# A change to a kernel

A Trainium2 kernel in raw Bass. Each change is traced through the code before it is run; then its result is given, and at the end why.

## The inputs

The reference program's inputs, by name, type and shape:

~~~text
x: float32 [64, 128, 512]
ctx_2048: float32 [64, 128, 512]
mask_BxS2_bk0: bool [64, 128]
L0_ffn_G: float32 [512, 8]
L0_ffn_gate_w: float32 [8, 64, 512]
L0_ffn_up_w: float32 [8, 64, 512]
L0_ffn_down_w: float32 [8, 512, 64]
L0_ffn_lora_A: float32 [8, 16, 512]
L0_ffn_lora_B: float32 [8, 512, 16]
~~~

## The kernel

This version passes the check below. Parts that the changes do not touch are left out, as marked.

~~~python
from contextlib import ExitStack
import numpy as np
import concourse.bass as bass
from concourse import mybir
F32 = mybir.dt.float32
F32R = mybir.dt.float32r
BF16 = mybir.dt.bfloat16
I32 = mybir.dt.int32
U32 = mybir.dt.uint32
U8 = mybir.dt.uint8
ALU = mybir.AluOpType
ACT = mybir.ActivationFunctionType
AX = mybir.AxisListType
B, S, D = 64, 128, 512
P = 128
KD = D // P
E, FE, R = 8, 64, 16
TOK = B * S
EPS = 1e-5
BIG = 1e30
SCALE = 1.0 / np.sqrt(float(D))
TB = 4
NB = B // TB
EP = E - 1
REGION = TOK + 2 * P
PADS = [REGION * e + P for e in range(EP)]
FIRST = [at + P for at in PADS]
NOWHERE = EP * REGION
ROWS = NOWHERE + P
XW, SHIFT, RSTD, W1, ROW1, W2, ROW2, TOKEN = 520, 512, 513, 514, 515, 516, 517, 518
ZW = D + XW
NQ = TOK // P + EP - 1
GU = 2 * FE + R
WE = KD * GU
Q = FE // 2
KG = 3 * Q
assert 2 * R == Q
BA = 11
KA = TB * BA - (EP - 1)
COVER = TB * BA + 2 * EP
KEPT = 64
GB, EB = 4, 3
assert E <= 1 << EB
GROUPS = [range(at, min(at + GB, hi)) for lo, hi in ((0, KA), (KA, NQ)) for at in range(lo, hi, GB)]
EARLY_GROUPS = -(-KA // GB)
assert COVER <= NQ
GP = 32
SEG = 3 * E
SWEEP = B + 2
WARM = 44, 12
SUMS_AT = sorted([*range(TB * 2 + 3, B, TB), B - 6, B - 2])
assert len(SUMS_AT) == 2 * E
TICKS = 2 * NQ + 3
TALLY, EARLY_TABLE = TB * BA + 4, TB * BA + 10
RANKED, SHARED, PACE, TABLE, SKIP = 1, 5, 3, 27, 34
RX, RC, RE = 11, 6, 16
assert RC % 2 == 0
CG, CT = D, D + E
CW = CT + KD * (S + E)
RO, RS = 9, 12
RI = RO + RS
IDENT, BEFORE, BASE, ROW0, LAST0, IOTA, NEXT, PART, SIGN, LOW, IDS, STRIPS, PACK = np.cumsum(
    [0, P, P, 2 * E, 2 * E, 2 * E, E, SEG, 1, 1, 1, TB, 2 * E]).tolist()
NCONST = PACK + len(GROUPS)
def xattn_moe(nc, x, cc, mask, wg, dn, g, consts, out):
    with ExitStack() as stack:
        def sb_of(held, name, shape, dt=F32):
            return held.enter_context(nc.sbuf_tensor(name, [P] + shape, dt))
        def sb(name, shape, dt=F32):
            return sb_of(stack, name, shape, dt)
        def sem(name):
            return stack.enter_context(nc.semaphore(name))
        def bank(name):
            return stack.enter_context(nc.psum_tensor(name, [P, 512], F32))
        bank0, bank1, bank2, bank3 = (bank(f"bank{i}") for i in range(4))
        rd_ps = [stack.enter_context(nc.psum_tensor(f"rd{i}", [P, 1024], F32)) for i in range(2)]
        RD, RG = 256, 768
        xT_ps, sc_ps, pT_ps, rt_ps = bank0, bank1, bank2, bank3
        GMEAN, TABLES, OVER, PROD, STRIP = 128, (64, 256), 448, 0, 128
# ... lines 80 to 86 left out
        const_sb = sb("const_sb", [NCONST])
        ident = const_sb[:, IDENT:IDENT + P]
        before, after, ones, tile_of = sb("before", [P], BF16), sb("after", [P], BF16), sb("ones", [P], BF16), sb("tile_of", [B], BF16)
# ... lines 90 to 97 left out
        Z = 16
# ... lines 99 to 128 left out
        def rows_of(q):
            slot = q % RI
            return z_own[:, slot, :] if slot < RO else z_shared[:, slot - RO, :]
        x1_rows = nc.dram_tensor("x1_rows", (ROWS, XW), F32).ap()
        z_rows = nc.dram_tensor("z_rows", (ROWS, ZW), F32).ap()
        x_loaded = [sem(f"x_loaded{i}") for i in range(RX)]
        cc_loaded = [sem(f"cc_loaded{i}") for i in range(RC)]
        const_loaded, g_loaded, wg_loaded, dn_loaded, dn_hi_ready, dn_low_left, dn_ready = map(
            sem, ("const_loaded", "g_loaded", "wg_loaded", "dn_loaded", "dn_hi_ready", "dn_low_left", "dn_ready"))
        mask_loaded = sem("mask_loaded")
        set_up, ones_set, pad_set, before_ready = sem("set_up"), sem("ones_set"), sem("pad_set"), sem("before_ready")
        st1_done, mv1_ready, early_step, norm_step, xn_ready = map(sem, ("st1_done", "mv1_ready", "early_step", "norm_step", "xn_ready"))
        x_var_ready, x_scale_ready, x_norm_ready = map(sem, ("x_var_ready", "x_scale_ready", "x_norm_ready"))
        xT_done, xnT_ready, scores_done = map(sem, ("xT_done", "xnT_ready", "scores_done"))
        any_ready, valid_done, valid_ready, bias_ready = map(sem, ("any_ready", "valid_done", "valid_ready", "bias_ready"))
        masked_ready, prob_ready, rinv_ready = map(sem, ("masked_ready", "prob_ready", "rinv_ready"))
        pT_done, pT_ready, readout_done, x1_ready = map(sem, ("pT_done", "pT_ready", "readout_done", "x1_ready"))
        st2_done, mv2_ready = map(sem, ("st2_done", "mv2_ready"))
        avg_set, mean_done, mean_ready, g_centred = map(sem, ("avg_set", "mean_done", "mean_ready", "g_centred"))
        strips_done, strips_ready, prod_done, prod_ready, part_ready = map(
            sem, ("strips_done", "strips_ready", "prod_done", "prod_ready", "part_ready"))
        after_set = sem("after_set")
        top_ready, which_ready, pair_ready, gap_step, turn_step, lexp_ready, hot_ready = map(
            sem, ("top_ready", "which_ready", "pair_ready", "gap_step", "turn_step", "lexp_ready", "hot_ready"))
        lsum_ready, linv_ready, count_done, place_ready, row_ready, token_ready, weight_ready = map(
            sem, ("lsum_ready", "linv_ready", "count_done", "place_ready", "row_ready", "token_ready", "weight_ready"))
        x1_scattered = [sem(f"x1_scattered{i}") for i in range(RE // TB)]
        total_done, tab_set, tab_step, table_ready, tabT_done, tabT_ready = map(
            sem, ("total_done", "tab_set", "tab_step", "table_ready", "tabT_done", "tabT_ready"))
        lanes_done, skip_ready = sem("lanes_done"), sem("skip_ready")
        padded = [sem(f"padded{k}") for k in range(2)]
        row_loaded = [sem(f"row_loaded{i}") for i in range(RI)]
        row_left = [sem(f"row_left{i}") for i in range(RI)]
        h_ready, hT_done, hT_ready, gu_done, th_ready, t1_ready, gg_ready, ggT_done, hi_ready, lo_ready, again, y_done, z_ready = map(
            sem, ("h_ready", "hT_done", "hT_ready", "gu_done", "th_ready", "t1_ready", "gg_ready", "ggT_done", "hi_ready", "lo_ready",
                  "again", "y_done", "z_ready"))
        def dn_part(i):
            return (dn_a, dn_b)[i % 2][:, i // 2, 0:D]
        def left(q, ring):
            return 16 * (q // ring)
        def all_left(n, slot, ring):
            return 16 * len(range(slot, n, ring))
        early = [(0, 1), (1, 2), (2, TB), (TB, TB + 2), (TB + 2, 2 * TB)]
        def early_group(n):
            return next(i for i, (lo, hi) in enumerate(early) if n < hi)
        def read_ahead(t):
            return {0: [], 1: [4, 5], 2: [6, 7], 3: [8, 9]}.get(t, [t + 6] if t + 6 < B else [])
        def in_sweep(t, stage):
            return 0 <= t - stage < B
        def blocks_of(i):
            return ((0, KA), (KA, NQ))[i]
        def groups_of(i):
            return ((0, EARLY_GROUPS), (EARLY_GROUPS, len(GROUPS)))[i]
        def in_tick(t, stage):
            return t - stage if 0 <= t - stage < 2 * NQ else None
        block = stack.enter_context(nc.Block())
        @block.sync
        def _(sp):
            def load_x(n):
                if n >= RX:
                    sp.wait_ge(x1_ready, n - RX + 1)
                sp.dma_start(x_sb[:, n % RX, 0:D], x[n]).then_inc(x_loaded[n % RX], 16)
            def load_cc(n):
                if n >= RC:
                    sp.wait_ge(readout_done, n - RC + 1)
                sp.dma_start(cc_sb[:, n % RC, :], cc[n]).then_inc(cc_loaded[n % RC], 16)
            load_x(0)
            load_x(1)
# ... lines 197 to 210 left out
            load_cc(5)
            sp.wait_ge(pad_set, 2)
            for n in range(5, B):
                if n + 1 < B:
                    load_cc(n + 1)
                if n + 6 < B:
                    load_x(n + 6)
                if n % 6 == 1 and (n - 7) // 6 in range(E):
                    e = (n - 7) // 6
                    sp.dma_start(wg_sb[:, e, :], wg[:, e, :]).then_inc(wg_loaded, 16)
                if n % 6 == 4 and (n - 10) // 6 in range(E):
                    at = (PADS + [NOWHERE])[(n - 10) // 6]
                    sp.dma_start(x1_rows[at:at + P, :], pad[:, D:ZW]).then_inc(padded[0], 16)
                if n + 6 in SUMS_AT:
                    i = SUMS_AT.index(n + 6)
                    sp.dma_start(dn_part(i).bitcast(F32), dn[:, i % 2, i // 2, :]).then_inc(dn_loaded, 16)
            def load_block(q):
                k, at = divmod(q, NQ)
                first = sp.value_load(first_row[KEPT:KEPT + 1, k, at:at + 1], min_val=0, max_val=ROWS - P)
                if q >= RI:
                    sp.wait_ge(row_left[q % RI], left(q, RI))
                if k == 0:
                    sp.dma_start(rows_of(q)[:, D:ZW], x1_rows[bass.ds(first, P), :]).then_inc(row_loaded[q % RI], 16)
                else:
                    sp.dma_start(rows_of(q), z_rows[bass.ds(first, P), :]).then_inc(row_loaded[q % RI], 16)
            def scattered(batches):
                for i in range(RE // TB):
                    sp.wait_ge(x1_scattered[i], all_left(batches, i, RE // TB) * TB)
            def blocks_left(n):
                for i in range(RI):
                    sp.wait_ge(row_left[i], all_left(n, i, RI))
            sp.wait_ge(tabT_ready, 1)
            sp.wait_ge(padded[0], 16 * E)
            scattered(BA)
            for q in range(2 * NQ):
                if q == RO:
                    for row in PADS + [NOWHERE]:
                        sp.dma_start(z_rows[row:row + P, :], pad[:]).then_inc(padded[1], 16)
                    sp.wait_ge(x1_ready, B)
                    sp.wait_ge(dn_ready, 2 * E)
                if q == KA:
                    sp.wait_ge(tabT_ready, 2)
                    scattered(NB)
                if q == NQ:
                    blocks_left(COVER)
                    sp.wait_ge(padded[1], 16 * E)
                if q == NQ + KA:
                    blocks_left(NQ)
# ... lines 259 to 261 left out
        def _(pe):
            def turn_x(n):
                pe.wait_ge(xn_ready, n + 1)
                if n >= 1:
                    pe.wait_ge(xnT_ready, n)
                for k in range(KD):
                    mm = pe.transpose(xT_ps[:, k * P:(k + 1) * P], xn[:, n % 2, k * P:(k + 1) * P], ident)
                mm.then_inc(xT_done, 1)
            def by_feature(n, k, width):
                at = CT + k * (S + E)
                return cc_sb[:, n % RC, at:at + width]
# ... lines 273 to 301 left out
            def context_by_g(i):
                pe.wait_ge(strips_ready, i + 1)
                pe.matmul(rd_ps[0][:, PROD:PROD + 2 * E], g_parts[:], const_sb[:, STRIPS:STRIPS + 2 * E], start=True, stop=True).then_inc(prod_done, 1)
            def mean_g():
                pe.wait_ge(avg_set, 1)
                pe.wait_ge(g_loaded, 16)
                for k in range(KD):
                    mm = pe.matmul(pT_ps[:, GMEAN:GMEAN + E], avg[:], g_sb[:, k, :], start=(k == 0), stop=(k == KD - 1))
                mm.then_inc(mean_done, 1)
            def turn_prob(n):
                pe.wait_ge(prob_ready, n + 1)
                if n >= 1:
                    pe.wait_ge(pT_ready, n)
                pe.transpose(pT_ps[:, 0:S], prob[:, n % 2, :], ident).then_inc(pT_done, 1)
            def readout(n):
                pe.wait_ge(pT_ready, n + 1)
                pe.wait_ge(prod_ready, n // 2 + 1)
                if n >= 2:
                    pe.wait_ge(x1_ready, n - 1)
                pe.matmul(rd_ps[n % 2][:, RD:512], pT[:, n % 2, :], cc_sb[:, n % RC, 0:512 - RD], start=True, stop=True)
                pe.matmul(rd_ps[n % 2][:, 512:RG + E], pT[:, n % 2, :], cc_sb[:, n % RC, 512 - RD:CT], start=True, stop=True).then_inc(readout_done, 1)
            def add_rest(m):
                pe.wait_ge(place_ready, m + 1)
                if m == 0:
                    pe.wait_ge(after_set, 1)
                counted, chosen = rt_ps[:, 0:TB * 2 * E], hot[:, m % 2, :, :].rearrange("p b f -> p (b f)")
                mm = pe.matmul(counted, after[:], chosen, start=False, stop=False, skip_group_check=True)
                for ahead in range(1, TB):
                    mm = pe.matmul(counted[:, 0:(TB - ahead) * 2 * E], ones[:], chosen[:, ahead * 2 * E:], start=False, stop=(ahead == TB - 1), skip_group_check=True)
                return mm
# ... lines 332 to 347 left out
            def total(m):
                add_rest(m - 1).then_inc(total_done, 1)
            def turn_table(i):
                (lo, hi), (first, last) = blocks_of(i), groups_of(i)
                pe.wait_ge(table_ready, 2 * i + 2)
                for k in range(4):
                    what = const_sb[:, PACK + first:PACK + last] if k < 2 else ident[:, lo:hi]
                    at = TABLES[i] + (k * (last - first) if k < 2 else 2 * (last - first) + (k - 2) * (hi - lo))
                    mm = pe.matmul(rt_ps[:, at:at + what.shape[1]], table[:, k:k + 1].broadcast_to([P, P]), what, start=False, stop=True, skip_group_check=True)
                mm.then_inc(tabT_done, 1)
            def warm_up(n):
                for _ in range(n):
                    pe.matmul(rd_ps[1][:, 512:512 + P], ones[:], ones[:], start=True, stop=True)
# ... lines 361 to 386 left out
            def turn_h(q):
                if q < NQ:
                    pe.wait_ge(h_ready, q + 1)
                else:
                    pe.wait_ge(row_loaded[q % RI], 16 * (q // RI + 1))
                if q >= 2:
                    pe.wait_ge(hT_ready, q - 1)
                for k in range(KD):
                    mm = pe.transpose(hT_ps[q % 2][:, k * P:(k + 1) * P], rows_of(q)[:, k * P:(k + 1) * P], ident)
                mm.then_inc(hT_done, 1)
            word = {}
            def expert_at(q):
                k, at = divmod(q, NQ)
                g = next(i for i, group in enumerate(GROUPS) if at in group)
                if q == 0:
                    pe.wait_ge(tabT_ready, 1)
                if q == KA:
                    pe.wait_ge(tabT_ready, 2)
                if at == GROUPS[g].start:
                    word[0] = pe.value_load(packed[KEPT:KEPT + 1, k, g:g + 1], min_val=0, max_val=(1 << EB * GB) - 1)
                return pe.snap(word[0] // (1 << EB * (at - GROUPS[g].start)) % (1 << EB) * WE, min_val=0, max_val=(E - 1) * WE)
            def gate_up(q, at):
                pe.wait_ge(hT_ready, q + 1)
                if q >= 2:
                    pe.wait_ge(gg_ready, q - 1)
                for k in range(KD):
                    mm = pe.matmul(gu_ps[q % 2][:, 0:GU], hT[:, q % 2, k, :], wg_flat[:, bass.ds(at + k * GU, GU)], start=(k == 0), stop=(k == KD - 1))
                mm.then_inc(gu_done, 1)
            def turn_gated(q):
                pe.wait_ge(gg_ready, q + 1)
                if q >= 1:
                    pe.wait_ge(lo_ready, q)
                pe.transpose(gT_ps[0:KG, 0:P], gg[:, q % 2, :], ident).then_inc(ggT_done, 1)
            def down(q, at):
                j = q % 2
                pe.wait_ge(lo_ready, q + 1)
                pe.wait_ge(again, q + 1)
                if q >= 2:
                    pe.wait_ge(z_ready, q - 1)
                pe.matmul(y_ps[j][:], ggT_a[:, j, :], a_flat[:, bass.ds(at, D)], start=True, stop=False)
                pe.matmul(y_ps[j][:], ggT_b[:, j, :], b_flat[:, bass.ds(at, D)], start=False, stop=True).then_inc(y_done, 1)
            pe.wait_ge(wg_loaded, 16 * E)
            pe.wait_ge(dn_ready, 2 * E)
            experts = {0: expert_at(0)}
            for t in range(TICKS):
# ... lines 432 to 459 left out
        def _(act):
            def keep_xT(n):
                act.wait_ge(xT_done, n + 1)
                if n >= 2:
                    act.wait_ge(scores_done, n - 1)
                act.copy(xnT[:, n % 2, :, :], xT_ps[:].rearrange("p (k s) -> p k s", k=KD)).then_inc(xnT_ready, 1)
            def keep_pT(n):
                act.wait_ge(pT_done, n + 1)
                if n >= 2:
                    act.wait_ge(readout_done, n - 1)
                act.activation(pT[:, n % 2, :], pT_ps[:, 0:S], ACT.Copy, scale=valid[:, n:n + 1]).then_inc(pT_ready, 1)
            def keep_strips(i):
                act.wait_ge(strips_done, i + 1)
                if i >= 1:
                    act.wait_ge(prod_done, i)
                act.copy(g_parts[:], rd_ps[0][:, STRIP:STRIP + S]).then_inc(strips_ready, 1)
            def keep_prod(i):
                slot = 2 * i % RC
                act.wait_ge(prod_done, i + 1)
                act.copy(cc_sb[:, slot:slot + 2, CG:CT], rd_ps[0][:, PROD:PROD + 2 * E].rearrange("p (n e) -> p n e", n=2)).then_inc(prod_ready, 1)
            def normalise_x(n):
                m, b = divmod(n, TB)
                if m < 2:
                    act.wait_ge(early_step, 5 * early_group(n) + 5)
                else:
                    act.wait_ge(x_norm_ready, 2 * (m - 1))
                if n >= 2:
                    act.wait_ge(xT_done, n - 1)
                act.activation(xn[:, n % 2, :], x_sb[:, n % RX, 0:D], ACT.Identity, scale=norm[:, m % 2, 0, b, 1:2],
                               bias=norm[:, m % 2, 0, b, 0:1]).then_inc(xn_ready, 1)
            def down_hi(i):
                act.wait_ge(dn_loaded, 16 * (i + 1))
                if i >= 2:
                    act.wait_ge(dn_ready, i - 1)
                act.activation(dn_hi[:, i % 2, :].bitcast(F32R), dn_part(i).bitcast(F32), ACT.Copy, scale=const_sb[:, SIGN:SIGN + 1]).then_inc(dn_hi_ready, 1)
            def down_left(i):
                act.wait_ge(dn_hi_ready, i + 1)
                act.activation(dn_part(i).bitcast(F32), dn_part(i).bitcast(F32), ACT.Copy, scale=const_sb[:, LOW:LOW + 1]).then_inc(dn_low_left, 1)
            def softmax_exp(n):
                act.wait_ge(masked_ready, n + 1)
                if n >= 2:
                    act.wait_ge(pT_done, n - 1)
                    act.wait_ge(rinv_ready, n - 1)
                act.activation(prob[:, n % 2, :], masked[:, n % 2, :], ACT.Exp, scale=-1.0, bias=rowmin[:, n % 2, :],
                               accum_out=rowsum[:, n % 2, :]).then_inc(prob_ready, 1)
            def router_exp(m):
                act.wait_ge(gap_step, 2 * m + 2)
                act.wait_ge(turn_step, 2 * m + 2)
                act.activation(lexp[:], lexp[:], ACT.Exp).then_inc(lexp_ready, 1)
            act.dma_start(mask_sb[0:B, :], mask).then_inc(mask_loaded, 16)
            act.dma_start(const_sb[:], consts).then_inc(const_loaded, 16)
            act.dma_start(g_sb[:], g).then_inc(g_loaded, 16)
            act.wait_ge(const_loaded, 16)
            act.copy(tile_of[:], ident[:, 0:B]).then_inc(before_ready, 1)
            act.copy(before[:], const_sb[:, BEFORE:BEFORE + P]).then_inc(before_ready, 1)
            act.copy(base[:], const_sb[:, BASE:BASE + 2 * E]).then_inc(before_ready, 1)
            normalise_x(0)
            act.wait_ge(valid_done, 1)
            act.copy(valid[:], rt_ps[:, 0:B]).then_inc(valid_ready, 1)
            act.wait_ge(valid_ready, 1)
            for t in range(SWEEP):
                if in_sweep(t, 2) and t % 2 == 0:
                    keep_strips((t - 2) // 2)
                if in_sweep(t, 2):
                    keep_pT(t - 2)
                if in_sweep(t, 2) and t % 2 == 0:
                    keep_prod((t - 2) // 2)
                if t + 2 in SUMS_AT:
                    down_hi(SUMS_AT.index(t + 2))
                if t in SUMS_AT:
                    down_left(SUMS_AT.index(t))
                if in_sweep(t, 0):
                    keep_xT(t)
                if in_sweep(t, 1):
                    softmax_exp(t - 1)
                if in_sweep(t, -1):
                    normalise_x(t + 1)
                if in_sweep(t, 8) and (t - 8) % TB == 0:
                    router_exp((t - 8) // TB)
            def normalise(q):
                row = rows_of(q)
                act.wait_ge(row_loaded[q % RI], 16 * (q // RI + 1))
                act.activation(row[:, 0:D], row[:, D:2 * D], ACT.Identity, scale=row[:, D + RSTD:D + RSTD + 1],
                               bias=row[:, D + SHIFT:D + SHIFT + 1]).then_inc(h_ready, 1)
            def keep_hT(q):
                act.wait_ge(hT_done, q + 1)
                if q >= 2:
                    act.wait_ge(gu_done, q - 1)
                act.copy(hT[:, q % 2, :, :], hT_ps[q % 2][:].rearrange("p (k s) -> p k s", k=KD)).then_inc(hT_ready, 1)
            def half_tanh(q):
                act.wait_ge(gu_done, q + 1)
                if q >= 2:
                    act.wait_ge(t1_ready, q - 1)
                act.activation(th[:, q % 2, :], gu_ps[q % 2][:, 0:FE], ACT.Tanh, scale=0.5).then_inc(th_ready, 1)
            def gated_hi(q):
                act.wait_ge(ggT_done, q + 1)
                if q >= 2:
                    act.wait_ge(y_done, q - 1)
                act.copy(ggT_a[0:KG, q % 2, :], gT_ps[0:KG, 0:P]).then_inc(hi_ready, 1)
            normalise(0)
            normalise(1)
# ... lines 561 to 573 left out
        def _(dve):
            def stats_x(n):
                dve.wait_ge(x_loaded[n % RX], 16 * (n // RX + 1))
                if n >= 2:
                    dve.wait_ge(mv1_ready, n - 1)
                dve.bn_stats(st1[:, n % 2, :], x_sb[:, n % RX, 0:D]).then_inc(st1_done, 1)
            def mean_x(n):
                m, b = divmod(n, TB)
                if m in (2, 3):
                    dve.wait_ge(early_step, 5 * early_group(n - 2 * TB) + 5)
                if m >= 4:
                    dve.wait_ge(x_norm_ready, 2 * (m - 3))
                dve.wait_ge(st1_done, n + 1)
                dve.bn_aggr(mv[:, m % 2, 0, b, :], st1[:, n % 2, :]).then_inc(mv1_ready, 1)
            def x_var(m):
                dve.wait_ge(mv1_ready, TB * (m + 1))
                if m >= 3:
                    dve.wait_ge(x_scale_ready, m - 2)
                    dve.wait_ge(x_norm_ready, 2 * (m - 2))
                else:
                    dve.wait_ge(early_step, 5 * len(early))
                dve.tensor_scalar(var[:, 0, :], mv[:, m % 2, 0, :, 1], EPS, None, ALU.add).then_inc(x_var_ready, 1)
            def x_norm(m):
                dve.wait_ge(x_scale_ready, m - 1)
                dve.wait_ge(x_var_ready, m - 1)
                dve.wait_ge(part_ready, TB * (m - 1))
                dve.scalar_tensor_tensor(out=norm[:, m % 2, 0, :, 0], in0=mv[:, m % 2, 0, :, 0], scalar=-1.0, in1=norm[:, m % 2, 0, :, 1],
                                         op0=ALU.mult, op1=ALU.mult).then_inc(x_norm_ready, 1)
                dve.tensor_tensor(std1[:, m % 2, :], var[:, 0, :], norm[:, m % 2, 0, :, 1], ALU.mult).then_inc(x_norm_ready, 1)
            def mask_rows():
                dve.wait_ge(mask_loaded, 16)
                dve.tensor_reduce(any_sb[0:B, :], mask_sb[0:B, :], AX.X, ALU.max).then_inc(any_ready, 1)
                dve.memset(bias[:], 0.0).then_inc(bias_ready, 1)
                dve.wait_ge(any_ready, 1)
                dve.wait_ge(bias_ready, 1)
                dve.tensor_scalar(bias[0:B, 0:S], mask_sb[0:B, :], any_sb[0:B, :], BIG, ALU.subtract, ALU.mult).then_inc(bias_ready, 1)
            def mask_scores(n):
                dve.wait_ge(scores_done, n + 1)
                if n >= 2:
                    dve.wait_ge(prob_ready, n - 1)
                dve.tensor_tensor_reduce(masked[:, n % 2, :], sc_ps[:, 0:S], zeros[:], -SCALE, 3e38, ALU.add, ALU.min,
                                         rowmin[:, n % 2, :]).then_inc(masked_ready, 1)
            def keep_part(n):
                m, b = divmod(n, TB)
                dve.tensor_scalar(x_sb[:, n % RX, D:D + E], sc_ps[:, S:S + E], std1[:, m % 2, b:b + 1], None, ALU.mult).then_inc(part_ready, 1)
            def row_weights(n):
                dve.wait_ge(prob_ready, n + 1)
                if n >= 2:
                    dve.wait_ge(x1_ready, n - 1)
                dve.reciprocal(rinv[:, n % 2, :], rowsum[:, n % 2, :]).then_inc(rinv_ready, 1)
            def add_readout(n):
# ... lines 625 to 631 left out
                dve.scalar_tensor_tensor(out=xe[:, n % RE, 0:D + E], in0=rd_ps[n % 2][:, RD:RG + E], scalar=rinv[:, n % 2, :], in1=x_sb[:, n % RX, :],
                                         op0=ALU.mult, op1=ALU.add).then_inc(x1_ready, 1)
            def stats_x1(n):
                dve.wait_ge(x1_ready, n + 1)
                if n >= 2:
                    dve.wait_ge(mv2_ready, n - 1)
                dve.bn_stats(st2[:, n % 2, :], xe[:, n % RE, 0:D]).then_inc(st2_done, 1)
            def mean_x1(n):
                m, b = divmod(n, TB)
                if m >= 2:
                    dve.wait_ge(norm_step, 4 * (m - 1))
                dve.wait_ge(st2_done, n + 1)
                dve.bn_aggr(mv[:, m % 2, 1, b, :], st2[:, n % 2, :]).then_inc(mv2_ready, 1)
            def slots_of(m):
                at = TB * m % RE
                return slice(at, at + TB)
            def best(n):
                m, b = divmod(n, TB)
                dve.wait_ge(x1_ready, n + 1)
                if m >= 2 and b == 0:
                    dve.wait_ge(gap_step, 2 * (m - 1))
                dve.max(top[:, m % 2, b, :], xe[:, n % RE, D:D + E]).then_inc(top_ready, 1)
            def which_best(n):
                m, b = divmod(n, TB)
                dve.wait_ge(top_ready, n + 1)
                if m >= 2 and b == 0:
                    dve.wait_ge(pair_ready, m - 1)
                dve.max_index(which[:, m % 2, b, :], top[:, m % 2, b, :], xe[:, n % RE, D:D + E]).then_inc(which_ready, 1)
            def choose_pair(m):
                first, second = which[:, m % 2, :, 0], which[:, m % 2, :, 1]
                dve.wait_ge(which_ready, TB * m + TB)
                if m >= 1:
                    dve.wait_ge(turn_step, 2 * m)
                    dve.wait_ge(hot_ready, m)
                dve.tensor_tensor(pair[:, :, 0], first, second, ALU.min)
                dve.tensor_tensor(pair[:, :, 1], first, second, ALU.max)
                dve.tensor_tensor(turned[:], first, second, ALU.is_gt).then_inc(pair_ready, 1)
            def choose_hot(m):
                dve.wait_ge(pair_ready, m + 1)
                if m >= 2:
                    dve.wait_ge(count_done, m)
                dve.tensor_tensor(hot[:, m % 2, :, :].rearrange("p b (k e) -> p b k e", k=2),
                                  pair[:].rearrange("p b (k o) -> p b k o", o=1).broadcast_to([P, TB, 2, E]),
                                  const_sb[:, IOTA:IOTA + E].rearrange("p (b k e) -> p b k e", b=1, k=1).broadcast_to([P, TB, 2, E]),
                                  ALU.is_equal).then_inc(hot_ready, 1)
            def locate_place(m):
                counted = rt_ps[:, 0:TB * 2 * E]
                dve.wait_ge(count_done, m + 1)
                dve.wait_ge(hot_ready, m + 1)
                if m >= 1:
                    dve.wait_ge(row_ready, m)
                dve.tensor_tensor(place[:].rearrange("p b k e -> p (b k e)"), counted, hot[:, m % 2, :, :].rearrange("p b f -> p (b f)"),
                                  ALU.mult).then_inc(place_ready, 1)
            def locate_row(m):
                dve.wait_ge(place_ready, m + 1)
                with nc.allow_low_precision(reason="one row number and zeros, exact in float32"):
                    dve.tensor_reduce(xe[:, slots_of(m), ROW1:ROW2 + 1:2].bitcast(I32), place[:], AX.X, ALU.add).then_inc(row_ready, 1)
            def weigh_sum(m):
                dve.wait_ge(lexp_ready, m + 1)
                dve.tensor_reduce(lsum[:], lexp[:, :, 0:E], AX.X, ALU.add).then_inc(lsum_ready, 1)
            def weigh_inverse(m):
                dve.wait_ge(lsum_ready, m + 1)
                dve.reciprocal(linv[:], lsum[:]).then_inc(linv_ready, 1)
            def weigh_row(m):
                own = slots_of(m)
                dve.wait_ge(linv_ready, m + 1)
                dve.scalar_tensor_tensor(out=xe[:, own, W1:W2 + 1:2], in0=lexp[:, :, E:E + 2], scalar=0.5,
                                         in1=linv[:].rearrange("p (b o) -> p b o", o=1).broadcast_to([P, TB, 2]),
                                         op0=ALU.mult, op1=ALU.mult).then_inc(weight_ready, 1)
            def number(m):
                dve.tensor_scalar(xe[:, slots_of(m), TOKEN].bitcast(I32), const_sb[:, IDS:IDS + TB], float(TB * P * m), None, ALU.add).then_inc(token_ready, 1)
            def centre_g():
                dve.wait_ge(mean_done, 1)
                dve.tensor_copy(g_mean[:], pT_ps[:, GMEAN:GMEAN + E]).then_inc(mean_ready, 1)
                dve.wait_ge(mean_ready, 1)
                dve.tensor_tensor(g_strip[:, :, 0:E], g_sb[:], g_mean[:].rearrange("p (k e) -> p k e", k=1).broadcast_to([P, KD, E]), ALU.subtract).then_inc(g_centred, 1)
            EARLY, LATE = 4, 26
            q_here = const_sb[:, PART:PART + 1]
            def per_pass(at, n):
                return const_sb[:, at:at + 2 * n].rearrange("p (k e) -> p k e", k=2)
            def tally():
                return rt_ps[:, 0:2 * E].rearrange("p (k e) -> p k e", k=2)
            def early_counts():
                dve.wait_ge(tab_set, 5)
                dve.wait_ge(total_done, 1)
                dve.tensor_tensor(counts[:], tally(), per_pass(ROW0, E), ALU.subtract).then_inc(tab_step, 1)
            def early_filled():
                dve.wait_ge(tab_step, 1)
                dve.tensor_scalar(filled[:], counts[:], 7, None, ALU.logical_shift_right).then_inc(tab_step, 1)
            def early_scan():
                dve.wait_ge(tab_step, 2)
                dve.tensor_scalar(scan[0][:, :, Z:Z + E], filled[:], 1.0, None, ALU.mult).then_inc(tab_step, 1)
                dve.tensor_scalar(filled128[:], filled[:], -float(P), None, ALU.mult).then_inc(tab_step, 1)
            def late_counts():
                dve.wait_ge(total_done, 2)
                dve.tensor_tensor(total127[:], tally(), per_pass(LAST0, E), ALU.subtract).then_inc(tab_step, 1)
                dve.wait_ge(tab_step, 17)
                dve.tensor_tensor(left_i[:], total127[:], filled128[:], ALU.add).then_inc(tab_step, 1)
                dve.wait_ge(tab_step, 18)
                dve.tensor_scalar(n_blocks[:], left_i[:], 7, None, ALU.logical_shift_right).then_inc(tab_step, 1)
                dve.wait_ge(tab_step, 19)
                dve.tensor_scalar(n_left[:], n_blocks[:], 1.0, None, ALU.mult).then_inc(tab_step, 1)
            def late_blocks():
# ... lines 735 to 737 left out
                dve.tensor_scalar(two, n_left[:], 2.0, None, ALU.min).then_inc(tab_step, 1)
                dve.scalar_tensor_tensor(out=starts[:, :, E:2 * E], in0=n_left[:], scalar=-float(P), in1=total127[:], op0=ALU.mult, op1=ALU.add).then_inc(tab_step, 1)
                dve.wait_ge(tab_step, 23)
                dve.tensor_tensor(others, n_left[:], two, ALU.subtract).then_inc(tab_step, 1)
                dve.tensor_tensor(starts[:, :, E:2 * E], starts[:, :, E:2 * E], per_pass(LAST0, E), ALU.add).then_inc(tab_step, 1)
                dve.wait_ge(tab_step, 25)
                dve.scalar_tensor_tensor(out=starts[:, :, 2 * E:SEG], in0=two, scalar=float(P), in1=starts[:, :, E:2 * E], op0=ALU.mult, op1=ALU.add).then_inc(tab_step, 1)
            def sum_step(done, i, n):
                have, to, step = scan[i % 2], scan[1 - i % 2], 1 << i
                dve.wait_ge(tab_step, done + i)
                dve.tensor_tensor(to[:, :, Z:Z + n], have[:, :, Z:Z + n], have[:, :, Z - step:Z - step + n], ALU.add).then_inc(tab_step, 1)
            def sum_up(done, steps, n):
                for i in range(steps):
                    sum_step(done, i, n)
            def place_blocks(done, n):
                dve.wait_ge(tab_step, done)
                dve.tensor_scalar(past[:, :, 0:n], scan[1][:, :, Z:Z + n], q_here, None, ALU.is_le).then_inc(tab_step, 1)
                dve.tensor_scalar(row_at[:, :, 0:n + 1], scan[1][:, :, Z - 1:Z + n], q_here, -float(P), ALU.subtract, ALU.mult).then_inc(tab_step, 1)
            def place_starts(done, n):
                dve.wait_ge(tab_step, done + 2)
                dve.tensor_tensor(row_at[:, :, 0:n + 1], row_at[:, :, 0:n + 1], starts[:, :, 0:n + 1], ALU.add).then_inc(tab_step, 1)
            def jump_blocks(done, n):
                dve.wait_ge(tab_step, done)
                dve.tensor_tensor(jump[:, :, 0:n], row_at[:, :, 1:n + 1], row_at[:, :, 0:n], ALU.subtract).then_inc(tab_step, 1)
                dve.tensor_tensor(picked[:, :, 0:n], past[:, :, 0:n],
                                  const_sb[:, NEXT:NEXT + n].rearrange("p (k e) -> p k e", k=1).broadcast_to([P, 2, n]), ALU.mult).then_inc(tab_step, 1)
            def jump_past(done, n):
                dve.wait_ge(tab_step, done + 2)
                dve.tensor_tensor(jump[:, :, 0:n], jump[:, :, 0:n], past[:, :, 0:n], ALU.mult).then_inc(tab_step, 1)
                dve.tensor_reduce(expert[:], picked[:, :, 0:n], AX.X, ALU.add).then_inc(tab_step, 1)
            def jump_sums(done, n):
                dve.wait_ge(tab_step, done + 4)
                dve.tensor_reduce(jumps[:], jump[:, :, 0:n], AX.X, ALU.add).then_inc(tab_step, 1)
            def set_table(done):
                dve.wait_ge(tab_step, done)
                dve.tensor_tensor(jumps[:], jumps[:], row_at[:, :, 0], ALU.add).then_inc(tab_step, 1)
                dve.tensor_scalar(table[:, 0:2], expert[:], 1.0, None, ALU.mult).then_inc(table_ready, 1)
            def set_rows(done):
                dve.wait_ge(tab_step, done + 1)
                dve.tensor_scalar(table[:, 2:4], jumps[:], float(NOWHERE), None, ALU.min).then_inc(table_ready, 1)
            def overlap():
                for i in (1, 2):
                    dve.tensor_tensor(bounds[:, :, i * E:i * E + E], per_pass(ROW0, E), filled128[:], ALU.subtract).then_inc(tab_step, 1)
                dve.wait_ge(tab_step, 42)
                dve.tensor_tensor(jump[:], bounds[:, :, 1:], bounds[:, :, 0:SEG], ALU.subtract).then_inc(tab_step, 1)
                dve.wait_ge(tab_step, 43)
                dve.tensor_tensor(jump[:], jump[:], past[:], ALU.mult).then_inc(tab_step, 1)
                dve.wait_ge(tab_step, 44)
                dve.tensor_reduce(over[:], jump[:], AX.X, ALU.add).then_inc(tab_step, 1)
            def overlap_lanes():
                dve.wait_ge(tab_step, 45)
                dve.wait_ge(table_ready, 4)
                dve.tensor_tensor(over[:], over[:], table[:, 2:4], ALU.subtract).then_inc(tab_step, 1)
                dve.wait_ge(tab_step, 46)
                dve.tensor_scalar(over[:], over[:], 0.0, float(P), ALU.max, ALU.min).then_inc(tab_step, 1)
                dve.wait_ge(tab_step, 47)
                for k in range(2):
                    dve.tensor_scalar(lanes[:, k, :], ident[:, KA:COVER], over[:, k:k + 1], None, ALU.mult).then_inc(tab_step, 1)
            def keep_skip():
                dve.wait_ge(lanes_done, 1)
                dve.tensor_scalar(skip[:].rearrange("p k q -> p (k q)"), rt_ps[:, OVER:OVER + 2 * (COVER - KA)], q_here, float(ROWS),
                                  ALU.is_gt, ALU.mult).then_inc(skip_ready, 1)
            def keep_table(i):
                (lo, hi), (first, last) = blocks_of(i), groups_of(i)
                at = TABLES[i] + 2 * (last - first)
                dve.wait_ge(tabT_done, i + 1)
                dve.tensor_copy(packed[KEPT:KEPT + 1, :, first:last], rt_ps[KEPT:KEPT + 1, TABLES[i]:at].rearrange("p (k g) -> p k g", k=2))
                dve.tensor_copy(first_row[KEPT:KEPT + 1, :, lo:hi],
                                rt_ps[KEPT:KEPT + 1, at:at + 2 * (hi - lo)].rearrange("p (k q) -> p k q", k=2)).then_inc(tabT_ready, 1)
# ... lines 807 to 902 left out
            def twice(rows):
                return bass.AP(tensor=rows.tensor, offset=rows.offset, ap=[list(rows.ap[0]), [Q, 2], [1, Q + R]])
            def halves(rows):
                return rows.rearrange("p (i c) -> p i c", c=Q)
            def gated(q):
# ... lines 908 to 911 left out
                dve.scalar_tensor_tensor(out=halves(t1[:, j, :])[:, 0:3:2, :], in0=halves(th[:, j, :]), scalar=1.0, in1=halves(gu_ps[j][:, 0:FE]),
                                         op0=ALU.add, op1=ALU.mult).then_inc(t1_ready, 1)
                dve.wait_ge(t1_ready, q + 1)
                if q >= 2:
# ... lines 916 to 918 left out
            def gated_lo(q):
                dve.wait_ge(hi_ready, q + 1)
                if q >= 2:
                    dve.wait_ge(y_done, q - 1)
                dve.tensor_tensor(ggT_b[0:KG, q % 2, :], gT_ps[0:KG, 0:P], ggT_a[0:KG, q % 2, :].bitcast(F32), ALU.subtract).then_inc(lo_ready, 1)
            def gated_again(q):
                dve.tensor_copy(ggT_a[KG:P, q % 2, :], ggT_a[0:Q, q % 2, :].bitcast(F32))
                dve.tensor_copy(ggT_b[KG:P, q % 2, :], ggT_a[2 * Q:KG, q % 2, :].bitcast(F32)).then_inc(again, 1)
            def add_expert(q):
                (k, at), row = divmod(q, NQ), rows_of(q)
# ... lines 929 to 934 left out
                dve.scalar_tensor_tensor(out=row[:, D:2 * D], in0=y_ps[q % 2][:], scalar=row[:, weight:weight + 1], in1=row[:, D:2 * D],
                                         op0=ALU.mult, op1=ALU.add).then_inc(z_ready, 1)
            dve.memset(t1[:, :, Q:2 * Q], 2.0)
            for t in range(TICKS):
# ... lines 939 to 979 left out
        def _(pool):
            def early_norms(i):
                lo, hi = early[i]
                m, b, done = lo // TB, slice(lo % TB, lo % TB + hi - lo), 5 * i
                pool.wait_ge(mv1_ready, hi)
                if i >= 1:
                    pool.wait_ge(early_step, done)
                pool.tensor_scalar(var[:, 0, b], mv[:, m, 0, b, 1], EPS, None, ALU.add).then_inc(early_step, 1)
                pool.tensor_scalar(neg[:, 0, b], mv[:, m, 0, b, 0], -1.0, None, ALU.mult).then_inc(early_step, 1)
                pool.wait_ge(early_step, done + 2)
                pool.tensor_tensor(norm[:, m, 0, b, 1], var[:, 0, b], nhalf[:, 0, b], ALU.pow).then_inc(early_step, 1)
                pool.wait_ge(early_step, done + 3)
                pool.tensor_tensor(norm[:, m, 0, b, 0], neg[:, 0, b], norm[:, m, 0, b, 1], ALU.mult).then_inc(early_step, 1)
                pool.tensor_tensor(std1[:, m, b], var[:, 0, b], norm[:, m, 0, b, 1], ALU.mult).then_inc(early_step, 1)
            def x_scale(m):
                pool.wait_ge(x_var_ready, m - 1)
                pool.wait_ge(xn_ready, TB * (m - 1))
                pool.tensor_tensor(norm[:, m % 2, 0, :, 1], var[:, 0, :], nhalf[:, 0, :], ALU.pow).then_inc(x_scale_ready, 1)
            def norms(m):
# ... lines 999 to 1001 left out
                if m >= 1:
                    pool.wait_ge(norm_step, 4 * m)
                pool.tensor_scalar(var[:, 1, :], mv[:, m % 2, 1, :, 1], EPS, None, ALU.add).then_inc(norm_step, 1)
                pool.tensor_scalar(neg[:, 1, :], mv[:, m % 2, 1, :, 0], -1.0, None, ALU.mult).then_inc(norm_step, 1)
                pool.wait_ge(norm_step, 4 * m + 2)
                pool.tensor_tensor(xe[:, own, RSTD], var[:, 1, :], nhalf[:, 1, :], ALU.pow).then_inc(norm_step, 1)
                pool.wait_ge(norm_step, 4 * m + 3)
                pool.tensor_tensor(xe[:, own, SHIFT], neg[:, 1, :], xe[:, own, RSTD], ALU.mult).then_inc(norm_step, 1)
            def gaps(m):
                mine = top[:, m % 2, :, :]
                own = slice(TB * m % RE, TB * m % RE + TB)
                pool.wait_ge(norm_step, 4 * m + 4)
                if m >= 1:
                    pool.wait_ge(weight_ready, m)
                pool.tensor_tensor(lexp[:, :, 0:E], mine, mine[:, :, 0:1].broadcast_to([P, TB, E]), ALU.subtract).then_inc(gap_step, 1)
                pool.wait_ge(gap_step, 2 * m + 1)
                pool.tensor_tensor(lexp[:, :, 0:E], lexp[:, :, 0:E], xe[:, own, RSTD:RSTD + 1].broadcast_to([P, TB, E]), ALU.mult).then_inc(gap_step, 1)
            def rows_at(row, at):
                return bass.IndirectOffsetOnAxis(ap=row[:, at:at + 1].bitcast(I32), axis=0)
            def turn_gaps(m):
                pool.wait_ge(gap_step, 2 * m + 2)
                pool.wait_ge(pair_ready, m + 1)
                pool.tensor_tensor(lexp[:, :, E], lexp[:, :, 1], turned[:], ALU.mult).then_inc(turn_step, 1)
                pool.wait_ge(turn_step, 2 * m + 1)
                pool.tensor_tensor(lexp[:, :, E + 1], lexp[:, :, 1], lexp[:, :, E], ALU.subtract).then_inc(turn_step, 1)
            def scatter_x1(n):
                m, row = n // TB, xe[:, n % RE, :]
                pool.wait_ge(row_ready, m + 1)
                pool.wait_ge(norm_step, 4 * m + 4)
                pool.wait_ge(token_ready, m + 1)
                pool.wait_ge(weight_ready, m + 1)
                pool.indirect_dma_start(out=x1_rows[:, :], out_offset=rows_at(row, ROW1), in_=row, in_offset=None,
                                        bounds_check=ROWS - 1, oob_is_err=False).then_inc(x1_scattered[m % (RE // TB)], 16)
            def down_parts(i):
                pool.wait_ge(dn_low_left, i + 1)
                pool.tensor_tensor(dn_part(i), dn_part(i).bitcast(F32), dn_hi[:, i % 2, :], ALU.add).then_inc(dn_ready, 1)
            def scatter_block(q):
                row = rows_of(q)
                pool.wait_ge(z_ready, q + 1)
                if q < NQ:
                    pool.indirect_dma_start(out=z_rows[:, :], out_offset=rows_at(row, D + ROW2), in_=row, in_offset=None,
                                            bounds_check=ROWS - 1, oob_is_err=False).then_inc(row_left[q % RI], 16)
                else:
                    pool.indirect_dma_start(out=out[:, :], out_offset=rows_at(row, D + TOKEN), in_=row[:, D:2 * D], in_offset=None,
                                            bounds_check=TOK - 1, oob_is_err=False).then_inc(row_left[q % RI], 16)
            pool.memset(ones[:], 1.0).then_inc(ones_set, 1)
            pool.memset(nhalf[:], -0.5).then_inc(set_up, 1)
            pool.memset(avg[:], 1.0 / D).then_inc(avg_set, 1)
            pool.memset(pad[:], 0.0).then_inc(pad_set, 1)
            pool.wait_ge(set_up, 1)
            for i in range(len(early)):
                early_norms(i)
            pool.wait_ge(pad_set, 1)
            pool.wait_ge(const_loaded, 16)
            pool.tensor_scalar(after[:], const_sb[:, BEFORE:BEFORE + P], -1.0, 1.0, ALU.mult, ALU.add).then_inc(after_set, 1)
            pool.tensor_scalar(pad[:, D + ROW2:D + TOKEN + 1].bitcast(I32), const_sb[:, PART:PART + 1].broadcast_to([P, 2]), float(ROWS), None, ALU.add).then_inc(pad_set, 1)
            for t in range(SWEEP):
                if t % TB == 2 and t // TB + 1 in range(2, NB):
                    x_scale(t // TB + 1)
                if in_sweep(t, 10):
                    pool.wait_ge(x1_ready, min(t - 2, B))
                    scatter_x1(t - 10)
                if in_sweep(t, 6) and (t - 6) % TB == 0:
                    norms((t - 6) // TB)
                if in_sweep(t, 7) and (t - 7) % TB == 0:
# ... lines 1067 to 1079 left out
def kernel(x, ctx_2048, mask_BxS2_bk0, L0_ffn_G, L0_ffn_gate_w, L0_ffn_up_w, L0_ffn_down_w, L0_ffn_lora_A, L0_ffn_lora_B):
    import concourse.bacc as bacc
    from concourse.bass_utils import run_bass_kernel_spmd
    x, ctx = np.asarray(x), np.asarray(ctx_2048)
    mask = np.asarray(mask_BxS2_bk0)
    g = np.asarray(L0_ffn_G).reshape(KD, P, E).transpose(1, 0, 2)
    by_feature = ctx.transpose(0, 2, 1).reshape(B, KD, P, S).transpose(0, 2, 1, 3)
    by_feature = np.concatenate([by_feature, np.broadcast_to(g, (B, P, KD, E))], 3).reshape(B, P, KD * (S + E))
    cc = np.concatenate([ctx, np.zeros((B, P, E), np.float32), by_feature], 2)
    gate, up, down, lora_a, lora_b = (np.asarray(w) for w in (L0_ffn_gate_w, L0_ffn_up_w, L0_ffn_down_w, L0_ffn_lora_A, L0_ffn_lora_B))
    into = np.concatenate([gate, up[:, :Q], lora_a, up[:, Q:]], 1)
    into = into.transpose(2, 0, 1).reshape(KD, P, E, GU).transpose(1, 2, 0, 3).reshape(P, E, KD * GU)
    down, lora_b = down.transpose(2, 0, 1), lora_b.transpose(2, 0, 1)
    back = np.stack([np.concatenate([down[:Q], lora_b, lora_b, down[Q:], again], 0) for again in (down[:Q], down[Q:])], 1)
    consts = np.zeros((P, NCONST), np.float32)
    consts[:, IDENT:IDENT + P] = np.eye(P)
    consts[:, BEFORE:BEFORE + P] = np.triu(np.ones((P, P)), 1)
    first = np.array(FIRST + FIRST[:1] * 2 + FIRST)
    consts[0, BASE:BASE + 2 * E] = first
    consts[:, ROW0:ROW0 + 2 * E] = first
    consts[:, LAST0:LAST0 + 2 * E] = first - (P - 1)
    consts[:, IOTA:IOTA + E] = np.arange(E)
    consts[:, NEXT:NEXT + SEG] = np.tile(np.append(np.ones(E - 1), 1 - E), 3)
    consts[:, NEXT + SEG - 1] = 0
    consts[:, PART] = np.arange(P)
    consts[Q + R:2 * Q, LOW] = consts[KG:, LOW] = 1
    consts[:, SIGN] = 1 - 2 * consts[:, LOW]
    for i, group in enumerate(GROUPS):
        consts[list(group), PACK + i] = 2.0 ** (EB * np.arange(len(group)))
    consts[:, IDS:IDS + TB] = np.arange(P)[:, None] + P * np.arange(TB)
    for j in range(4):
        at = STRIPS + j // 2 * E
        consts[j * GP:j * GP + E, at:at + E] = np.eye(E)
    arrays = {"x": x, "cc": cc, "mask": mask, "wg": into, "dn": back, "g": g, "consts": consts}
    arrays = {f"in_{n}": np.ascontiguousarray(a) for n, a in arrays.items()}
    nc = bacc.Bacc("TRN2", target_bir_lowering=False, num_devices=1)
    args = [nc.dram_tensor(n, a.shape, mybir.dt.from_np(a.dtype), kind="ExternalInput").ap() for n, a in arrays.items()]
    args.append(nc.dram_tensor("out_x", (TOK, D), F32, kind="ExternalOutput").ap())
    xattn_moe(nc, *args)
    return run_bass_kernel_spmd(nc, [arrays], core_ids=[0]).results[0]["out_x"].reshape(B, S, D)
~~~

## The check

Each version is built for the chip and then run in the instruction-level simulator with its race detector on. The run must end, and the outputs must be finite and agree with the reference within bounds. A version can fail by a data race, a semaphore race, a deadlock, NaN or inf, wrong values, a read of memory that it has not written, or a refusal by the build. The simulator fills memory that was never written with NaN and refuses most reads of bytes that still belong to an earlier tile.

## Change 1, to the kernel above

~~~diff
--- before.py
+++ after.py
@@ -62,7 +62,7 @@
 IDENT, BEFORE, BASE, ROW0, LAST0, IOTA, NEXT, PART, SIGN, LOW, IDS, STRIPS, PACK = np.cumsum(
     [0, P, P, 2 * E, 2 * E, 2 * E, E, SEG, 1, 1, 1, TB, 2 * E]).tolist()
 NCONST = PACK + len(GROUPS)
-def xattn_moe(nc, x, cc, mask, wg, dn, g, consts, out):
+def xattn_moe(nc, x, cc, mask, wg, dn, dn_rest, g, consts, out):
     with ExitStack() as stack:
         def sb_of(held, name, shape, dt=F32):
             return held.enter_context(nc.sbuf_tensor(name, [P] + shape, dt))
@@ -147,7 +147,7 @@
         avg_set, mean_done, mean_ready, g_centred = map(sem, ("avg_set", "mean_done", "mean_ready", "g_centred"))
         strips_done, strips_ready, prod_done, prod_ready, part_ready = map(
             sem, ("strips_done", "strips_ready", "prod_done", "prod_ready", "part_ready"))
-        after_set = sem("after_set")
+        after_set, dn_hi_set = sem("after_set"), sem("dn_hi_set")
         top_ready, which_ready, pair_ready, gap_step, turn_step, lexp_ready, hot_ready = map(
             sem, ("top_ready", "which_ready", "pair_ready", "gap_step", "turn_step", "lexp_ready", "hot_ready"))
         lsum_ready, linv_ready, count_done, place_ready, row_ready, token_ready, weight_ready = map(
@@ -164,6 +164,8 @@
                   "again", "y_done", "z_ready"))
         def dn_part(i):
             return (dn_a, dn_b)[i % 2][:, i // 2, 0:D]
+        def down_rows(i):
+            return slice(0, P) if i % 2 == 0 else slice(KG, P)
         def left(q, ring):
             return 16 * (q // ring)
         def all_left(n, slot, ring):
@@ -223,7 +225,10 @@
                     sp.dma_start(x1_rows[at:at + P, :], pad[:, D:ZW]).then_inc(padded[0], 16)
                 if n + 6 in SUMS_AT:
                     i = SUMS_AT.index(n + 6)
-                    sp.dma_start(dn_part(i).bitcast(F32), dn[:, i % 2, i // 2, :]).then_inc(dn_loaded, 16)
+                    if i % 2 == 0:
+                        sp.dma_start(dn_part(i).bitcast(F32), dn[:, i // 2, :]).then_inc(dn_loaded, 16)
+                    else:
+                        sp.dma_start(dn_part(i)[KG:P, :].bitcast(F32), dn_rest[:, i // 2, :]).then_inc(dn_loaded, 16)
             def load_block(q):
                 k, at = divmod(q, NQ)
                 first = sp.value_load(first_row[KEPT:KEPT + 1, k, at:at + 1], min_val=0, max_val=ROWS - P)
@@ -491,7 +496,13 @@
                 act.wait_ge(dn_loaded, 16 * (i + 1))
                 if i >= 2:
                     act.wait_ge(dn_ready, i - 1)
-                act.activation(dn_hi[:, i % 2, :].bitcast(F32R), dn_part(i).bitcast(F32), ACT.Copy, scale=const_sb[:, SIGN:SIGN + 1]).then_inc(dn_hi_ready, 1)
+                if i == 1:
+                    act.wait_ge(dn_hi_set, 1)
+                own = down_rows(i)
+                act.activation(dn_hi[own, i % 2, :].bitcast(F32R), dn_part(i)[own, :].bitcast(F32), ACT.Copy, scale=const_sb[own, SIGN:SIGN + 1]).then_inc(dn_hi_ready, 1)
+            def down_same(i):
+                act.wait_ge(dn_ready, i)
+                act.copy(dn_part(i)[0:KG, :], dn_part(i - 1)[0:KG, :].bitcast(F32)).then_inc(dn_low_left, 1)
             def down_left(i):
                 act.wait_ge(dn_hi_ready, i + 1)
                 act.activation(dn_part(i).bitcast(F32), dn_part(i).bitcast(F32), ACT.Copy, scale=const_sb[:, LOW:LOW + 1]).then_inc(dn_low_left, 1)
@@ -527,7 +538,11 @@
                 if t + 2 in SUMS_AT:
                     down_hi(SUMS_AT.index(t + 2))
                 if t in SUMS_AT:
-                    down_left(SUMS_AT.index(t))
+                    i = SUMS_AT.index(t)
+                    if i % 2 == 0:
+                        down_left(i)
+                    else:
+                        down_same(i)
                 if in_sweep(t, 0):
                     keep_xT(t)
                 if in_sweep(t, 1):
@@ -1034,6 +1049,7 @@
                                         bounds_check=ROWS - 1, oob_is_err=False).then_inc(x1_scattered[m % (RE // TB)], 16)
             def down_parts(i):
                 pool.wait_ge(dn_low_left, i + 1)
+                pool.wait_ge(dn_hi_ready, i + 1)
                 pool.tensor_tensor(dn_part(i), dn_part(i).bitcast(F32), dn_hi[:, i % 2, :], ALU.add).then_inc(dn_ready, 1)
             def scatter_block(q):
                 row = rows_of(q)
@@ -1051,6 +1067,7 @@
             pool.wait_ge(set_up, 1)
             for i in range(len(early)):
                 early_norms(i)
+            pool.memset(dn_hi[:, 1, :], 0.0).then_inc(dn_hi_set, 1)
             pool.wait_ge(pad_set, 1)
             pool.wait_ge(const_loaded, 16)
             pool.tensor_scalar(after[:], const_sb[:, BEFORE:BEFORE + P], -1.0, 1.0, ALU.mult, ALU.add).then_inc(after_set, 1)
@@ -1090,7 +1107,7 @@
     into = np.concatenate([gate, up[:, :Q], lora_a, up[:, Q:]], 1)
     into = into.transpose(2, 0, 1).reshape(KD, P, E, GU).transpose(1, 2, 0, 3).reshape(P, E, KD * GU)
     down, lora_b = down.transpose(2, 0, 1), lora_b.transpose(2, 0, 1)
-    back = np.stack([np.concatenate([down[:Q], lora_b, lora_b, down[Q:], again], 0) for again in (down[:Q], down[Q:])], 1)
+    back = np.concatenate([down[:Q], lora_b, lora_b, down[Q:], down[:Q]], 0)
     consts = np.zeros((P, NCONST), np.float32)
     consts[:, IDENT:IDENT + P] = np.eye(P)
     consts[:, BEFORE:BEFORE + P] = np.triu(np.ones((P, P)), 1)
@@ -1110,7 +1127,7 @@
     for j in range(4):
         at = STRIPS + j // 2 * E
         consts[j * GP:j * GP + E, at:at + E] = np.eye(E)
-    arrays = {"x": x, "cc": cc, "mask": mask, "wg": into, "dn": back, "g": g, "consts": consts}
+    arrays = {"x": x, "cc": cc, "mask": mask, "wg": into, "dn": back, "dn_rest": down[Q:], "g": g, "consts": consts}
     arrays = {f"in_{n}": np.ascontiguousarray(a) for n, a in arrays.items()}
     nc = bacc.Bacc("TRN2", target_bir_lowering=False, num_devices=1)
     args = [nc.dram_tensor(n, a.shape, mybir.dt.from_np(a.dtype), kind="ExternalInput").ap() for n, a in arrays.items()]
~~~

### Trace

1. Hunks in order.
   - The signature gains `dn_rest`. The semaphore `dn_hi_set` is added.
   - `down_rows(i)` gives partitions 0:128 for even `i` and 96:128 for odd.
   - SP loads even parts from `dn` (now [128, E, D]) and odd parts only into partitions 96:128 of `dn_b`, from `dn_rest`.
   - `down_hi` works on `own` rows and waits on `dn_hi_set` at `i == 1`.
   - `down_same` copies `dn_a` rows 0:96 into `dn_b` and increments `dn_low_left`. The Act sweep picks `down_left` for even `i`, `down_same` for odd.
   - `down_parts` gains a wait on `dn_hi_ready`.
   - Pool clears `dn_hi[:, 1, :]`.
   - The host's `back` loses its stacked second form, and `dn_rest` is `down[Q:]`.

2. Host shapes. Q = 32, R = 16, KG = 96. After its transpose `down` is [64, E, D]. `back` is 32+16+16+32+32 = 128 rows, so `dn[:, i // 2, :]` is [128, 512], matching `dn_part(i)`. `dn_rest` has 32 rows, so `dn_rest[:, i // 2, :]` is [32, 512], matching partitions 96:128. The dict order x, cc, mask, wg, dn, dn_rest, g, consts agrees with the new signature.

3. Is the arithmetic of the odd parts the same? LOW is 1 on rows 48:64 and 96:128, and SIGN is -1 there.
   - Formerly every row of part `i` became `LOW*d + round(SIGN*d)`: the rounded value where LOW is 0, the residual where it is 1.
   - Rows 0:96 of the old second stack were the same concatenation as the first, so the old `dn_b` rows 0:96 held the same finished values as `dn_a` rows 0:96.
   - `down_same` copies those finished values, and `down_parts` then adds `dn_hi[0:96, 1, :]`, which must be zero.
   - Rows 96:128 formerly held `down[Q:]` scaled by LOW = 1, which changes nothing. They now stay raw and receive `-round(d)`, giving the same residual.
   - Rounding an already rounded value again leaves it alone. The values match.

4. Who zeroes `dn_hi` slot 1, rows 0:96? `pool.memset(dn_hi[:, 1, :], 0.0).then_inc(dn_hi_set, 1)` writes all 128 rows once. Odd `down_hi` writes only 96:128 and even ones use slot 0, so the zeros survive to i = 15. Order against `down_hi(1)`: `act.wait_ge(dn_hi_set, 1)`. Later odd calls follow on Act, each also waiting on `dn_ready`.

5. Does Pool's own read of the cleared rows need a wait? The Trainium skill warns that Pool instructions do not order the Q7 cores among themselves. Here `down_parts(1)` waits `dn_hi_ready >= 2`, raised by `down_hi(1)`, which itself waited on `dn_hi_set`. The chain memset, `dn_hi_set`, `down_hi(1)`, `dn_hi_ready`, `down_parts(1)` settles it.

6. Sweep ticks. `range(11, 64, 4)` gives 14 entries. With 58 and 62, SUMS_AT is 11, 15, ..., 55, 58, 59, 62, 63: 16 entries. `down_hi(i)` runs two ticks before its entry.
   - First trip, i = 0: hi at t = 9, `down_left(0)` at 11 raises `dn_low_left` to 1.
   - i = 1: hi at 13, and `down_same(1)` at 15 waits `dn_ready >= 1`, so `down_parts(0)` is complete before `dn_a` is read.
   - i = 7: hi at 37, same at 39, waiting `dn_ready >= 7`.
   - i = 15: hi at 61 waits `dn_ready >= 14`; same at 63 waits 15, then raises `dn_low_left` to 16.

   Increments stay in index order on one engine, so `dn_low_left >= i + 1` still names part `i`.

7. Does the removed `down_left` take a wait with it for odd `i`? It held `act.wait_ge(dn_hi_ready, i + 1)`, which had implied to Pool that `down_hi` was complete. The new `pool.wait_ge(dn_hi_ready, i + 1)` in `down_parts` carries that. It also brings the DMA order, because `down_hi(i)` waited on `dn_loaded`. Pool's in-place overwrite of rows 96:128 therefore follows both the load and Act's read.

8. Are all rows of `dn_b` written before Pool reads them? Rows 0:96 come from `down_same`, covered by `dn_low_left >= i + 1`. Rows 96:128 come from the load. The two writers touch disjoint partitions, so neither needs the other. Nothing is read unwritten.

9. Reuse of `dn_hi` slot 1: `down_hi(3)` waits `dn_ready >= 2`, meaning `down_parts(1)` has finished reading. Sound.

10. `dn_loaded` shared by loads in flight. Parts 12 and 13 are issued at n = 52 and 53, and Act waits on 16·13. A count could be filled by the later load if its engines differed. The Trainium skill gives k as the largest divisor up to 16 of the slowest dims: 128 gives 16, and 32 also gives 16. Both loads therefore use all 16 engines from one SP queue, and on each engine the strongly ordered increment of part 13 lands after part 12's data. A count of 16·13 still needs care: if nothing else showed that part 12's load had landed, an engine posting twice before another posts once could fill it. That count was there with two 128-row loads as well. Act's wait comes several ticks after the issue, and the smaller second load changes neither the number of increments nor their order on an engine.

11. Is a cycle possible through the new Act wait in `down_same`? The tight cases are i = 13 (t = 59, needing `down_parts(12)` of entry 58) and i = 15 (t = 63, needing entry 62). `down_parts(12)` needs `dn_low_left >= 13` and `dn_hi_ready >= 13`, which Act raises by t = 58. Pool's placement of `down_parts` is in the left-out lines. The original `down_hi(14)` at Act t = 60 already waited for `down_parts(12)`, so Pool cannot place it much later.
   - If Pool places it at tick 58 or 59, the furthest scatter that precedes it there is `scatter_x1(49)` with `x1_ready >= 57`. That needs `readout(56)`, whose `keep_pT(56)` runs at Act t = 58, before the new wait.
   - `x_scale(15)` needs `xn_ready >= 56`, raised at Act t = 54.

   No printed line makes Pool depend on Act beyond the new wait at those ticks.

12. Early wait: `down_hi(1)` at t = 13 needs the memset, queued after `early_norms`, whose last input is `mv1_ready >= 8`. That comes from x loads and DVE statistics and needs nothing past Act t = 13. The printed Pool stream has no wait between `early_norms` and the memset.

13. Operand legality. Partition starts are 0 and 96, and `const_sb[own, SIGN:SIGN + 1]` starts on the same partition as its input. `down_same` writes the finished part's dtype, and Pool writes it once more in that dtype, as the matmul operand had before. The memset goes through `dn_hi`'s plain dtype; its declaration is left out, as is whether it shares bytes with another buffer.

14. Weighing. No printed line yields wrong values, an unordered pair or an unwritten read. The riskiest new access is `down_same` reading `dn_a` just finished by Pool; `act.wait_ge(dn_ready, i)` closes it. What remains is the unseen Pool tick of `down_parts` against Act t = 59 and 63, and the unseen allocation of `dn_hi`. The forecast is that the version will pass.

Verdict before the run: it passes the check (chance of passing: 86 in 100).

### Result

The version passed the check.

## Why change 1 passed

A near version failed with a data race:

~~~text
RaceCondition: Serialization hazard (Pool instruction with Q7 core 6 reading SBUF partitions 96-111 then Pool instruction with Q7 core 0 reading SBUF partitions 96-111): the earlier instruction is Pool instruction #70 and engine Pool is only synchronized with Pool instructions through #69 when the current instruction issues; two Q7 cores both reading, or both writing, the same 16 SBUF partitions at the same time can corrupt data and hang the Pool engine (seen on trn2 hardware). Make the Pool engine wait for the earlier instruction's completion before it issues the current one.
Earlier instruction:
[cut]
~~~

From that version to this one:

~~~diff
--- before.py
+++ after.py
@@ -148,5 +148,5 @@
         strips_done, strips_ready, prod_done, prod_ready, part_ready = map(
             sem, ("strips_done", "strips_ready", "prod_done", "prod_ready", "part_ready"))
-        after_set = sem("after_set")
+        after_set, dn_hi_set = sem("after_set"), sem("dn_hi_set")
         top_ready, which_ready, pair_ready, gap_step, turn_step, lexp_ready, hot_ready = map(
             sem, ("top_ready", "which_ready", "pair_ready", "gap_step", "turn_step", "lexp_ready", "hot_ready"))
@@ -497,4 +497,6 @@
                 if i >= 2:
                     act.wait_ge(dn_ready, i - 1)
+                if i == 1:
+                    act.wait_ge(dn_hi_set, 1)
                 own = down_rows(i)
                 act.activation(dn_hi[own, i % 2, :].bitcast(F32R), dn_part(i)[own, :].bitcast(F32), ACT.Copy, scale=const_sb[own, SIGN:SIGN + 1]).then_inc(dn_hi_ready, 1)
@@ -1049,6 +1051,5 @@
                 pool.wait_ge(dn_low_left, i + 1)
                 pool.wait_ge(dn_hi_ready, i + 1)
-                own = down_rows(i)
-                pool.tensor_tensor(dn_part(i)[own, :], dn_part(i)[own, :].bitcast(F32), dn_hi[own, i % 2, :], ALU.add).then_inc(dn_ready, 1)
+                pool.tensor_tensor(dn_part(i), dn_part(i).bitcast(F32), dn_hi[:, i % 2, :], ALU.add).then_inc(dn_ready, 1)
             def scatter_block(q):
                 row = rows_of(q)
@@ -1067,4 +1068,5 @@
             for i in range(len(early)):
                 early_norms(i)
+            pool.memset(dn_hi[:, 1, :], 0.0).then_inc(dn_hi_set, 1)
             pool.wait_ge(pad_set, 1)
             pool.wait_ge(const_loaded, 16)
~~~

The weakest place is the Pool add of an odd part. Only partitions 96 to 127 need it, because rows 0 to 95 arrive finished from `down_same`. The near version added just those: `pool.tensor_tensor(dn_part(i)[own, :], ...)`, with `own` starting at 96. Pool counts its Q7 cores from the operand's start partition, so core 0 read 96 to 111. In a Pool instruction that starts at partition 0, core 6 reads those partitions. The message names exactly that: core 6, then core 0, with Pool synchronised only through #69 when #70 was the earlier instruction. The later one is an odd `down_parts`: the add is the only Pool read that differs between the two versions, and the other version passes. Which instruction #70 is, the message as cut does not say.

The deciding rule comes from the message: two cores may not read the same 16 partitions without Pool waiting for the earlier completion. Waits on Act's semaphores did not supply that.

Here the add covers all 128 partitions, `pool.tensor_tensor(dn_part(i), dn_part(i).bitcast(F32), dn_hi[:, i % 2, :], ALU.add)`, so each core keeps its own 16. Full width then needs zeros in rows 0 to 95 of `dn_hi` slot 1: `pool.memset(dn_hi[:, 1, :], 0.0)` writes them, and `act.wait_ge(dn_hi_set, 1)` orders it before `down_hi(1)`.

The trace in hindsight. The forecast was right. Steps 3, 4 and 5 carried it: the copied values, the zeros that a full-width add needs, and the chain memset, `dn_hi_set`, `down_hi(1)`, `dn_hi_ready`, `down_parts(1)`. What is missing is the real risk: step 5 applies the Q7 rule only to the cleared rows, and step 13 checks partition starts only for Act's operands. No step notes that the Pool add stays at start partition 0 and so keeps one core per 16 partitions; step 14 names `down_same` instead. The pass settles, for the simulator, the doubts of steps 11 and 13 about the unseen tick of `down_parts` and the unseen declaration of `dn_hi`. The count of step 10 on a chip: not run.

To carry over. When a change narrows or widens the partition range of a Pool instruction, recount which Q7 core takes which 16 partitions from the operand's start, and look for a completion wait against neighbouring Pool instructions with another start. If full width is kept instead, check that the extra rows hold neutral values, ordered before the read.
